# A change to a kernel

A Trainium2 kernel in raw Bass. Each change is traced through the code before it is run; then its result is given, and at the end why.

## The inputs

From the reference program:

~~~python
kernel_name = 'mk_recurrent_d2_jaxref_r4_5c9c62'
~~~

The reference program's inputs, by name, type and shape:

~~~text
L0_attn_x: float32 [8, 512, 256]
L0_attn_W_in: float32 [256, 64]
L0_attn_b_in: float32 [64]
L0_attn_W_gate: float32 [256, 256]
L0_attn_b_gate: float32 [256]
L0_attn_A: float32 [64, 64]
L0_attn_Bm: float32 [64, 64]
L0_attn_C: float32 [256, 64]
L0_attn_D: float32 [256, 64]
L0_attn_W_out: float32 [256, 256]
L0_attn_b_out: float32 [256]
L0_ffn_wf: float32 [256, 256]
L0_ffn_uf: float32 [256, 256]
L0_ffn_bf: float32 [256]
L0_ffn_wi: float32 [256, 256]
L0_ffn_ui: float32 [256, 256]
L0_ffn_bi: float32 [256]
L0_ffn_wc: float32 [256, 256]
L0_ffn_uc: float32 [256, 256]
L0_ffn_bc: float32 [256]
L0_ffn_wo: float32 [256, 256]
L0_ffn_uo: float32 [256, 256]
L0_ffn_bo: float32 [256]
L0_ffn_in_c: float32 [256]
L1_attn_W_key: float32 [256, 256]
L1_attn_W_query: float32 [256, 256]
L1_attn_W_value: float32 [256, 256]
L1_attn_W_proj: float32 [256, 256]
L1_ffn_prototypes: float32 [32, 256]
L1_ffn_B: float32 [32, 16, 256]
L1_ffn_A: float32 [32, 256, 16]
L1_ffn_bias: float32 [32, 256]
L1_ffn_temp: float32 []
~~~

## The kernel

This version passes the check below. Parts that the changes do not touch are left out, as marked.

~~~python
from contextlib import ExitStack
import concourse.bass as bass
from concourse import mybir
F32 = mybir.dt.float32
BF16 = mybir.dt.bfloat16
U32 = mybir.dt.uint32
ALU = mybir.AluOpType
ACT = mybir.ActivationFunctionType
AX = mybir.AxisListType
B, T, D = 8, 512, 256
ST = 64
P = 128
KT = D // P
NT = T // P
H, HD = 16, 16
NP, RANK = 32, 16
NR = NP * RANK
HALF = T // 2
HT = NT // 2
STEPS = T // B // 2
EPS = 1e-5
SPLIT = 3
PAIRS = [(0, 0), (0, 1), (0, 2), (1, 0), (1, 1), (2, 0)]
BLOCKS = [(0, 3), (3, 2), (5, 1)]
KS = len(PAIRS) * HD
# ... lines 26 to 30 left out
G = 4
GH = H // G
# ... lines 33 to 40 left out
LEAD = 6
# ... lines 42 to 45 left out
        self.sem, self.per, self.step, self.credit = handle, per, step, credit
    def at(self, it, n):
        return it * (self.per * self.step) + (n * self.step + self.credit)
def two_layers(nc, a, out):
    ctx = ExitStack()
    with ctx:
        def sb(name, shape, dt=F32):
            return ctx.enter_context(nc.sbuf_tensor(name, shape, dt))
        def sem(name):
            return ctx.enter_context(nc.semaphore(name))
# ... lines 56 to 65 left out
        HU = sb("HU", [P, B, T])
        w_cd = sb("w_cd", [P, D])
        w_out = sb("w_out", [P, KT, D])
        w_qk = sb("w_qk", [P, 2, KT, D])
# ... lines 70 to 75 left out
        ident = sb("ident", [P, P])
# ... lines 77 to 80 left out
        mhalf = sb("mhalf", [P, NT])
        eps = sb("eps", [P, NT])
        iota = sb("iota", [P, NP])
        ones = sb("ones", [P, P])
        p2 = sb("p2", [P, NP])
        ntemp = sb("ntemp", [P, 1])
        atemp = sb("atemp", [P, 1])
        bout = sb("bout", [P, D])
        UC = sb("UC", [P, NT, D])
# ... lines 90 to 92 left out
        XT = sb("XT", [P, KT, T])
        GT = sb("GT", [P, KT, T])
        WX = sb("WX", [P, NT, D])
        X1 = sb("X1", [P, NT, D])
        XNB = sb("XNB", [P, NT, D])
        YS = sb("YS", [P, KT, T])
        SG = sb("SG", [P, NT, D])
        S1 = sb("S1", [P, NT, D])
        XT1 = sb("XT1", [P, KT, T])
        QF = sb("QF", [P, 2 * KT, T])
        QB = sb("QB", [P, SPLIT, 2 * KT, T], BF16)
        OS = sb("OS", [P, T])
# ... lines 105 to 107 left out
        stb = sb("stb", [P, 2 * NT])
        amv = sb("amv", [P, B, HT, 2])
        abn = sb("abn", [P, B, HT, 6])
        minus = sb("minus", [P, NT])
        bnst = sb("bnst", [P, NT, 6])
        mv = sb("mv", [P, NT, 2])
        rst = sb("rst", [P, NT])
        mrs = sb("mrs", [P, NT])
        half1 = sb("half1", [P, 1])
        x2 = sb("x2", [P, NT])
# ... lines 118 to 130 left out
        AT = sb("AT", [P, NT, D])
# ... lines 132 to 153 left out
        w_uo = part(KT, D)
# ... lines 155 to 157 left out
        XB = part(2, KT, HALF)
        CT = part(KT, T)
# ... lines 160 to 168 left out
        ptsq = SG2[:, 0, 0:KT * NP].rearrange("p (a b) -> p a b", b=NP)
# ... lines 170 to 173 left out
        VA = part(NT, H, 32)
        R1 = YS[:, :, :].rearrange("p a b -> p (a b)").rearrange("p (t o) -> p t o", t=NT)
        bo = OS[:, 0:D]
        HMS = (HM, QF[:, 3, :])
        AO = QF[:, 0:KT, :]
        PS = ctx.enter_context(nc.psum_tensor("PS", [P, 8, 512], F32))
        ld_in = sem("ld_in")
        ld_w = sem("ld_w")
        ld_b = sem("ld_b")
        const = sem("const")
        init = sem("init")
# ... lines 185 to 204 left out
        b_xt = count("b_xt", 2)
        b_u = count("b_u", 2)
        b_ue = count("b_ue", 2)
        b_sx = [dcount(f"b_sx{e}", 1) for e in range(2)]
        a_ss = sem("a_ss")
        c_x = [dcount(f"c_x{n}", 1) for n in range(2)]
        c_u = [count(f"c_u{n}", 1) for n in range(2)]
# ... lines 212 to 216 left out
        c_c = count("c_c", 2 * 4, 5)
        c_hs = [count(f"c_hs{n}", n + 1) for n in range(2)]
        c_gs = dcount("c_gs", 2)
# ... lines 220 to 225 stand in the diff
        f_act = sem("f_act")
        f_set = sem("f_set")
        l_xt, l_gt, l_wx, l_x, l_st = (dcount(n, 1) for n in ("l_xt", "l_gt", "l_wx", "l_x", "l_st"))
        x_n = count("x_n", NT)
        y_mm = count("y_mm", KT)
        y_v = count("y_v", KT)
        y_p = count("y_p", 2)
        g_h = count("g_h", 1)
        p_xn = count("p_xn", 1)
        p_hq = count("p_hq", 1)
        g_t = count("g_t", 3)
        p_sg = count("p_sg", 1)
        s_mm = count("s_mm", 2)
        s_v = count("s_v", 2)
        s_p = count("s_p", 2)
        n_st = count("n_st", 2 * NT)
        n_rs = count("n_rs", 2)
        n_mr = count("n_mr", 2)
        n_xn = count("n_xn", NT)
        n_x2 = count("n_x2", NT)
        n_tr = count("n_tr", KT)
        n_xt = count("n_xt", KT)
        q_mm = count("q_mm", 4)
        q_e = count("q_e", 4)
        q_r = count("q_r", 4)
        q_1 = count("q_1", 2)
        q_2 = count("q_2", 2)
# ... lines 253 to 268 left out
        m_ld = [dcount(f"m_ld{n}", 2) for n in range(G)]
# ... lines 270 to 306 left out
        loads_b = [
            (w_uo, rows(a["uoT"])), (w_cd[0:ST, :], a["CT"]), (w_cd[ST:P, :], a["DT"]),
            (w_out[:, :, :], rows(a["W_out"])),
            (QF[:, 0, :].rearrange("p (k n) -> p k n", k=KT), rows(a["WqT"])),
            (QF[:, 1, :].rearrange("p (k n) -> p k n", k=KT), rows(a["WkT"])), (w_v[:, :, :], rows(a["WvT"])),
            (w_pr[:, :, :], rows(a["WpT"])), (w_b[:, :, :], rows(a["BT"])), (w_a[:, :, :], rows(a["AT"])),
# ... lines 313 to 317 left out
        def _(sp):
# ... lines 319 to 323 left out
            def hold():
                sp.sem_inc(carried, 1)
# ... lines 326 to 362 left out
            def pair(it, late, more):
                at = it + late * (B // 2)
                for e in range(2):
                    if not late:
                        if more:
                            sp.wait_ge(b_xn.sem, b_xn.at(it, e + 1))
                            hold()
                            load_late(it + 1, e)
                        save_late(it, e)
                    save_half(it, e, late)
                    sp.wait_ge(c_z.sem, c_z.at(at, 5 * (e + 1)))
                    hold()
                    if more:
                        load_half(it + 1, e, late)
                    else:
                        load_half(0, e, 1)
            with sp.Fori(0, B // 2 - 1) as it:
                pair(it, 0, True)
            for e in range(2):
                sp.wait_ge(b_sx[e].sem, b_sx[e].at(B // 2 - 1, 0))
            pair(B // 2 - 1, 0, False)
            for e in range(2):
                sp.wait_ge(b_sx[e].sem, b_sx[e].at(B // 2, 0))
# ... lines 386 to 393 stand in the diff
                hold()
                sp.wait_ge(p_sg.sem, p_sg.at(b, 0))
                hold()
                sp.wait_ge(x_n.sem, x_n.at(b, 0))
                sp.dma_start(XT[:, :, :], xt_d[one].rearrange("o p k t -> p (o k) t")).then_inc(l_xt.sem, 16)
                sp.dma_start(GT[:, :, :], gt_d[one].rearrange("o p k t -> p (o k) t")).then_inc(l_gt.sem, 16)
                sp.dma_start(WX[:, :, :], wx_d[one].rearrange("o p j d -> p (o j) d")).then_inc(l_wx.sem, 16)
                sp.dma_start(stb[:, :], st_d[one].rearrange("o p c -> p (o c)")).then_inc(l_st.sem, 16)
            def load_rows(b):
                sp.wait_ge(x_sv.sem, x_sv.at(b, 0))
                hold()
# ... lines 405 to 464 left out
                    load_operands(b + 1, 2, True)
            sp.wait_ge(c_gs.sem, c_gs.at(B // 2 + 1, 0))
            sp.wait_ge(c_ws.sem, c_ws.at(B // 2 + 1, 0))
# ... lines 468 to 473 stand in the diff
            sp.wait_ge(c_ws.sem, 16 * (2 * B + 1))
            load_gates(1)
            save_x1(0)
            load_rows(1)
# ... lines 478 to 483 stand in the diff
                stage1(b, True, True)
                stage2(b, True)
                stage3(b, True)
# ... lines 487 to 496 left out
        def _(pool):
# ... lines 498 to 566 left out
            with pool.Fori(0, B // 2) as it:
                pool.wait_ge(c_u[1].sem, c_u[1].at(it, 1))
# ... lines 569 to 571 left out
                pool.wait_ge(c_hs[0].sem, c_hs[0].at(it, 1))
                late_deviations(it, 1)
                pool.wait_ge(b_sc.sem, b_sc.at(it, 2))
                pool.wait_ge(b_ue.sem, b_ue.at(it, 2))
# ... lines 576 to 594 stand in the diff
            def gate_states(b):
                pool.wait_ge(y_v.sem, y_v.at(b, KT))
                pool.wait_ge(g_h.sem, g_h.at(b, 1))
                g_.tensor_tensor(YS[:, :, :], YS[:, :, :], GT[:, :, :], ALU.mult).then_inc(y_p.sem, 1)
                pool.wait_ge(y_p.sem, y_p.at(b, 1))
                g_.tensor_tensor(YS[:, :, :], YS[:, :, :], XT[:, :, :], ALU.add).then_inc(y_p.sem, 1)
            def add_bias(b):
                pool.wait_ge(x_n.sem, x_n.at(b, NT))
                g_.tensor_tensor(XNB[:, :, :], XNB[:, :, :],
                                 bout[:, :].unsqueeze(1).to_broadcast([P, NT, D]), ALU.add
                                 ).then_inc(p_xn.sem, 1)
            def gate_hidden(b):
                pool.wait_ge(g_t.sem, g_t.at(b, 3))
                g_.tensor_tensor(SG[:, :, :], SG[:, :, :], WX[:, :, :], ALU.mult).then_inc(p_sg.sem, 1)
            def residual(b):
                pool.wait_ge(p_sg.sem, p_sg.at(b, 1))
                pool.wait_ge(s_v.sem, s_v.at(b, 2))
                g_.tensor_tensor(S1[:, :, :], S1[:, :, :], SG[:, :, :], ALU.mult).then_inc(s_p.sem, 1)
# ... lines 613 to 627 stand in the diff
                                 near[:, :, :].rearrange("p a b -> p (a b)"), halves[:, :], ALU.pow
                                 ).then_inc(d_p.sem, 1)
            def stage1(b, more, more2):
                if more2:
                    add_final(b + 2)
# ... lines 633 to 635 left out
            def stage3(b, more2):
                if more2:
                    gate_hidden(b + 2)
                    gate_states(b + 2)
                    add_bias(b + 2)
            def stage0(b, more):
# ... lines 642 to 653 stand in the diff
            gate_states(1)
            add_bias(1)
            stage0(0, True)
            with pool.Fori(0, B - 2) as b:
# ... lines 658 to 664 left out
        def _(pe):
# ... lines 666 to 670 left out
            def turn_rows(bank, rows_of, done):
                for k in range(KT):
                    for j in range(HT):
                        mm = pe.transpose(PS[:, bank, k * HALF + j * P:k * HALF + (j + 1) * P],
                                          rows_of[:, j, k * P:(k + 1) * P], ident[:, :])
                mm.then_inc(done, 1)
            def project_in(bank, turned_rows, done):
                for k in range(KT):
                    mm = pe.matmul(PS[ST:P, bank, 0:HALF], w_in[:, k], turned_rows[:, k], start=(k == 0),
                                   stop=(k == KT - 1))
                mm.then_inc(done, 1)
            for i in range(B + 1):
# ... lines 683 to 686 left out
                    turn_rows(i % 4, xnp[i % 4], a_tr)
                if i:
                    pe.wait_ge(a_xt, i)
# ... lines 690 to 701 stand in the diff
                pe.wait_ge(b_xn.sem, b_xn.at(it, e + 1))
                pe.wait_ge(b_xt.sem, b_xt.at(it, e))
                turn_rows(5, xnp[e], b_tr.sem)
            def late_project(it, e):
# ... lines 706 to 712 stand in the diff
                    for k in range(KT):
                        work.append((PS[:, z, m * HALF:(m + 1) * HALF], w_x[:, z, k, m * P:(m + 1) * P],
                                     XB[:, n, k], m == k == 0, False, None, z, m))
                for z, m in gates:
                    for k in range(KT):
                        work.append((PS[:, z, m * HALF:(m + 1) * HALF], w_c[:, z, k, m * P:(m + 1) * P],
                                     CT[:, k, late * HALF:(late + 1) * HALF], False, k == KT - 1,
                                     c_z if m == k == 1 else None, z, m))
                for m in range(KT):
                    for k in range(KT):
                        work.append((PS[:, 3, m * HALF:(m + 1) * HALF], w_gate[:, k, m * P:(m + 1) * P],
# ... lines 724 to 731 left out
                for s, (o, lhs, rhs, first, last, done, z, m) in enumerate(work):
# ... lines 733 to 743 left out
                    if s == len(gates) * KT:
                        pe.wait_ge(c_c.sem, c_c.at(b, 4 * n))
                    mm = pe.matmul(o, lhs, rhs, start=first, stop=last, skip_group_check=True)
                    if done:
                        mm.then_inc(done.sem, 1)
                    if not late and s == 14:
# ... lines 750 to 770 stand in the diff
                return PS[:, bank + j // 2, j % 2 * D:(j % 2 + 1) * D]
            def mix(b, m, after):
                if m == 0 and after:
                    pe.wait_ge(e_v.sem, e_v.at(b - 2, 2))
                hu = HU[:, bass.ds(b, 1), :].rearrange("p o t -> p (o t)")
                pe.matmul(PS[:, 6 + m, :], w_cd[:, m * P:(m + 1) * P], hu, start=True, stop=True
                          ).then_inc(y_mm.sem, 1)
            def leave(b, n):
                if n == 0:
                    pe.wait_ge(w_e.sem, w_e.at(b, 0))
                    pe.wait_ge(h_e.sem, h_e.at(b, 0))
                    pe.wait_ge(y_p.sem, y_p.at(b, 2))
                for j in (2 * n, 2 * n + 1):
                    for k in range(KT):
                        mm = pe.matmul(tokens(6, j), YS[:, k, j * P:(j + 1) * P], w_out[:, k],
                                       start=(k == 0), stop=(k == KT - 1))
                mm.then_inc(s_mm.sem, 1)
            def normal_turn(b):
                pe.wait_ge(v_e.sem, v_e.at(b - 1, 2))
                pe.wait_ge(n_xn.sem, n_xn.at(b, NT))
                for k in range(KT):
                    for j in range(NT):
                        mm = pe.transpose(PS[:, 6 + k, j * P:(j + 1) * P], S1[:, j, k * P:(k + 1) * P],
                                          ident[:, :])
                    mm.then_inc(n_tr.sem, 1)
            def query_key(b, n):
                if n == 0:
                    pe.wait_ge(n_xt.sem, n_xt.at(b, KT))
                elif n > 1:
                    pe.wait_ge(q_r.sem, q_r.at(b, n - 1))
                for k in range(KT):
                    mm = pe.matmul(PS[:, 6 + n % 2, :], w_qk[:, n // 2, k, n % 2 * P:(n % 2 + 1) * P],
                                   XT1[:, k], start=(k == 0), stop=(k == KT - 1))
                mm.then_inc(q_mm.sem, 1)
            def distance(b):
                pe.wait_ge(q_r.sem, q_r.at(b, 3))
                for j in range(NT):
                    for k in range(KT):
                        mm = pe.matmul(PS[:, 6, j * NP:(j + 1) * NP], XT1[:, k, j * P:(j + 1) * P],
# ... lines 810 to 990 left out
            def stage3(b, more, more2):
                side = {0: [lambda: values(b, 2)], 2: [lambda: values_turn(b, 2)]}
                if more2:
                    side[1] = [lambda: mix(b + 2, 0, True)]
                    side[2].append(lambda: mix(b + 2, 1, True))
# ... lines 996 to 998 left out
                        side.setdefault(4 + j, []).append(lambda j=j: low_rank_turn(b + 1, j, more2))
                    side[8] = [lambda: weights_turn(b + 1)]
                stage(b, 3, side, (b + 1, 0) if more else None)
# ... lines 1002 to 1018 stand in the diff
            pe.wait_ge(init, 8)
            pe.wait_ge(q_r.sem, q_r.at(0, 4))
            pe.wait_ge(d_v.sem, d_v.at(0, 1))
            for m in range(KT):
                mix(1, m, False)
# ... lines 1024 to 1027 left out
            pe.wait_ge(y_v.sem, y_v.at(1, 2))
# ... lines 1029 to 1050 left out
        def _(act):
            s_ = nc.scalar
# ... lines 1053 to 1056 left out
            for i in range(B + 1):
# ... lines 1058 to 1060 left out
                if i:
                    act.wait_ge(a_u, i)
                    s_.activation(HU[ST:P, i - 1, 0:HALF], PS[ST:P, 4 + (i - 1) % 2, 0:HALF], ACT.Identity,
                                  bias=b_in[ST:P, 0:1]).then_inc(a_ue, 1)
            act.wait_ge(ld_w, 16 * len(loads))
            s_.mul(b_z[:, 0:2], b_z[:, 0:2], 0.5).then_inc(act_init, 1)
            s_.mul(b_z[:, 3], b_z[:, 3], 0.5).then_inc(act_init, 1)
# ... lines 1068 to 1070 left out
            def take_turned(it, e):
                act.wait_ge(b_tr.sem, b_tr.at(it, e + 1))
                act.wait_ge(b_sx[e].sem, b_sx[e].at(it, 0))
                s_.copy(xtl[e], PS[:, 5, :].rearrange("p (k t) -> p k t", k=KT)).then_inc(b_xt.sem, 1)
            def take_inputs(it, e):
# ... lines 1076 to 1082 stand in the diff
                    nxt = (step + 1) % (2 * STEPS)
                    if s == 0:
                        act.wait_ge(c_hs[n].sem, c_hs[n].at(b, 0))
                    s_.activation(HB[0:ST, nxt], PS[0:ST, 7, 0:B], ACT.Tanh).then_inc(c_h.sem, 1)
                    if s in tasks:
                        z, m = tasks[s]
                        if m == 0:
                            act.wait_ge(c_z.sem, c_z.at(b, 5 * n + z + 1))
                            if z < 3:
                                act.wait_ge(c_c.sem, c_c.at(b, 4 * n))
                            else:
                                act.wait_ge(c_gs.sem, c_gs.at(b, n))
                        dst = TG[:, z, m] if z < 3 else GS[:, m]
                        s_.activation(dst, PS[:, z, m * HALF:(m + 1) * HALF], ACT.Tanh,
                                      bias=b_z[:, z, m:m + 1], scale=(1.0 if z == 2 else 0.5)
                                      ).then_inc(c_t.sem, 1)
                    if not late and s == 16:
# ... lines 1100 to 1110 stand in the diff
            def normal_again(b, half):
                if half == 0:
                    act.wait_ge(l_st.sem, l_st.at(b, 1))
                    act.wait_ge(l_x.sem, l_x.at(b, 1))
                    act.wait_ge(s_v.sem, s_v.at(b, 0))
                for j in (2 * half, 2 * half + 1):
                    s_.activation(XNB[:, j], X1[:, j], ACT.Identity, scale=stb[:, j:j + 1],
                                  bias=stb[:, NT + j:NT + j + 1]).then_inc(x_n.sem, 1)
            def hidden(b, n):
                if n == 0:
                    act.wait_ge(p_hq.sem, p_hq.at(b, 1))
                    s_.activation(WX[:, :, :], WX[:, :, :], ACT.Tanh).then_inc(g_t.sem, 1)
                elif n == 1:
                    act.wait_ge(g_t.sem, g_t.at(b, 1))
                    act.wait_ge(s_p.sem, s_p.at(b, 0))
                    act.wait_ge(n_x2.sem, n_x2.at(b, 0))
                    s_.activation(SG[:, :, :], WX[:, :, :], ACT.Tanh, scale=0.5).then_inc(g_t.sem, 1)
                else:
                    act.wait_ge(g_t.sem, g_t.at(b, 2))
                    s_.activation(SG[:, :, :], SG[:, :, :], ACT.Identity, scale=0.5, bias=half1[:, 0:1]
                                  ).then_inc(g_t.sem, 1)
            def open_gate(b):
                act.wait_ge(l_gt.sem, l_gt.at(b, 1))
                s_.activation(GT[:, :, :], GT[:, :, :], ACT.Identity, scale=0.5, bias=half1[:, 0:1]
                              ).then_inc(g_h.sem, 1)
            def normalise(b, upto):
                act.wait_ge(n_mr.sem, n_mr.at(b, 2))
                for j in range(upto):
                    s_.activation(S1[:, j], X1[:, j], ACT.Identity, scale=rst[:, j:j + 1],
                                  bias=mrs[:, j:j + 1]).then_inc(n_xn.sem, 1)
# ... lines 1141 to 1155 left out
            def take_normal(b, upto):
                act.wait_ge(v_mm.sem, v_mm.at(b, 0))
                for k in range(upto):
                    act.wait_ge(n_tr.sem, n_tr.at(b, k + 1))
                    s_.copy(XT1[:, k], PS[:, 6 + k, :]).then_inc(n_xt.sem, 1)
            def square(b, half):
                act.wait_ge(n_xn.sem, n_xn.at(b, NT))
                for j in (2 * half, 2 * half + 1):
                    s_.activation(SG[:, j], S1[:, j], ACT.Square, accum_out=x2[:, j:j + 1]
                                  ).then_inc(n_x2.sem, 1)
            def take_query_key(b, n):
                if n == 0:
                    act.wait_ge(q_st.sem, q_st.at(b, 0))
                act.wait_ge(q_mm.sem, q_mm.at(b, n + 1))
                s_.copy(QB[:, 0, n], PS[:, 6 + n % 2, :]).then_inc(q_e.sem, 1)
            def middle(b, c):
                act.wait_ge(q_r.sem, q_r.at(b, KT * (c + 1)))
                s_.copy(QB[:, 1, c * KT:(c + 1) * KT], QF[:, c * KT:(c + 1) * KT]).then_inc(q_1.sem, 1)
# ... lines 1174 to 1256 left out
            def stage3(b, more, more2):
                side = {1: [lambda: take_values(b, 2)]}
                if more2:
                    side[0] = [lambda: hidden(b + 2, 2)]
                    side[2] = [lambda: normal_again(b + 2, 0)]
                    side[3] = [lambda: normal_again(b + 2, 1)]
                if more:
                    side[6] = [lambda: maxima_high(b + 1, 0)]
                    side[7] = [lambda: take_maxima(b + 1, 0)]
                    for j in range(NT):
                        side.setdefault(4 + j, []).append(lambda j=j: take_low_rank(b + 1, j))
# ... lines 1268 to 1286 stand in the diff
                hidden(1, n)
            for half in range(2):
                normal_again(1, half)
# ... lines 1290 to 1313 left out
        def _(dve):
# ... lines 1315 to 1318 left out
            def hold():
                v_.memset(scratch[:, :], 0.0)
            v_.memset(HB[0:ST, 0], 0.0)
            v_.memset(w_ab[:, ST:], 0.0).then_inc(init, 1)
            def aggregate(st, b, base, parts, to):
                dve.wait_ge(st.sem, st.at(b, base + NT))
                hold()
                for j in range(NT):
                    v_.bn_aggr(to[:, j], parts[:, j]).then_inc(st.sem, 1)
# ... lines 1328 to 1358 left out
            def normalise_late(it, e):
# ... lines 1360 to 1369 left out
                for j in range(HT):
                    mm = v_.tensor_scalar(xnp[e][:, j], xin[e][:, j], amv[:, e, j, 0:1],
                                          est[:, e, 0, j:j + 1], ALU.subtract, ALU.mult)
                mm.then_inc(b_xn.sem, 1)
            def half(b, n, late):
# ... lines 1375 to 1380 left out
                dve.wait_ge(c_c.sem, c_c.at(b, 4 * n + 2))
                v_.tensor_tensor(c, c, CA, ALU.add).then_inc(c_c.sem, 1)
                dve.wait_ge(c_c.sem, c_c.at(b, 4 * n + 3))
                v_.tensor_scalar(c, c, 0.5, None, ALU.mult).then_inc(c_c.sem, 1)
                dve.wait_ge(c_z.sem, c_z.at(b, 5 * n + 5))
                dve.wait_ge(c_ws.sem, c_ws.at(b, n))
                v_.tensor_copy(WS, PS[:, 4, :].rearrange("p (j d) -> p j d", d=D)).then_inc(c_w.sem, 1)
            with dve.Fori(0, B // 2) as it:
                for n in range(2):
                    normalise_late(it, n)
# ... lines 1391 to 1408 stand in the diff
                dve.wait_ge(y_mm.sem, y_mm.at(b, m + 1))
                v_.tensor_tensor(YS[:, m], PS[:, 6 + m, :], XT[:, m], ALU.subtract).then_inc(y_v.sem, 1)
            def left(b, n):
                if n == 0:
                    dve.wait_ge(p_xn.sem, p_xn.at(b, 1))
                dve.wait_ge(s_mm.sem, s_mm.at(b, n + 1))
                v_.tensor_tensor(S1[:, 2 * n:2 * n + 2], PS[:, 6 + n, :].rearrange("p (j d) -> p j d", d=D),
                                 XNB[:, 2 * n:2 * n + 2], ALU.add).then_inc(s_v.sem, 1)
            def gather_statistics(b):
                dve.wait_ge(s_p.sem, s_p.at(b, 2))
# ... lines 1419 to 1422 left out
            def remainder(b, n):
                if n == 0:
                    dve.wait_ge(z_mm.sem, z_mm.at(b - 1, 0))
                    dve.wait_ge(q_1.sem, q_1.at(b, 0))
                    dve.wait_ge(h_t.sem, h_t.at(b, 0))
                dve.wait_ge(q_e.sem, q_e.at(b, n + 1))
                v_.tensor_tensor(QF[:, n], PS[:, 6 + n % 2, :], QB[:, 0, n], ALU.subtract).then_inc(q_r.sem, 1)
            def last(b, c):
                dve.wait_ge(q_1.sem, q_1.at(b, c + 1))
                v_.tensor_tensor(QB[:, 2, c * KT:(c + 1) * KT], QF[:, c * KT:(c + 1) * KT],
                                 QB[:, 1, c * KT:(c + 1) * KT], ALU.subtract).then_inc(q_2.sem, 1)
# ... lines 1434 to 1582 left out
            def stage3(b, more, more2):
                side = {6: [lambda: divide(b, 2)]}
                if more2:
                    side[4] = [lambda: mixed(b + 2, 0)]
                    side[6].insert(0, lambda: mixed(b + 2, 1))
                if more:
                    side[8] = [lambda: weigh(b + 1, 0)]
                    side[10] = [lambda: weigh(b + 1, 1), lambda: weigh(b + 1, 2)]
                    stage(side, (b + 1, 0))
# ... lines 1592 to 1629 stand in the diff
            for m in range(KT):
                mixed(1, m)
            choose(0)
            dve.wait_ge(f_set, 2)
# ... lines 1634 to 1695 left out
~~~

## The check

Each version is built for the chip and then run in the instruction-level simulator with its race detector on. The run must end, and the outputs must be finite and agree with the reference within bounds. A version can fail by a data race, a semaphore race, a deadlock, NaN or inf, wrong values, a read of memory that it has not written, or a refusal by the build. The simulator fills memory that was never written with NaN and refuses most reads of bytes that still belong to an earlier tile.

## Change 1, to the kernel above

~~~diff
--- before.py
+++ after.py
@@ -220,6 +220,16 @@
         c_ws = dcount("c_ws", 2)
         f_p2 = sem("f_p2")
         f_y = sem("f_y")
+        f_pp = sem("f_pp")
+        f_u = sem("f_u")
+        f_w = sem("f_w")
+        f_t = sem("f_t")
+        f_s = sem("f_s")
+        f_rs = sem("f_rs")
+        f_mr = sem("f_mr")
+        f_tr = sem("f_tr")
+        f_xt = sem("f_xt")
+        f_q = sem("f_q")
         w_p = sem("w_p")
         f_e = sem("f_e")
         f_pe = sem("f_pe")
@@ -386,8 +396,7 @@
             sp.wait_ge(b_sc.sem, b_sc.at(B // 2, 0))
             sp.dma_start(st_d.rearrange("b p c -> p b c"), sst[:, :, :, :].rearrange("p b c j -> p b (c j)")
                          ).then_inc(a_ss, 16)
-            with sp.Fori(0, B // 2 - 1) as it:
-                pair(it, 1, True)
+            pair(0, 1, True)
             def load_gates(b):
                 one = bass.ds(b, 1)
                 sp.wait_ge(y_p.sem, y_p.at(b, 0))
@@ -468,6 +477,8 @@
             sp.wait_ge(a_ss, 16)
             load_gates(0)
             load_rows(0)
+            with sp.Fori(1, B // 2 - 1) as it:
+                pair(it, 1, True)
             save_half(B // 2 - 1, 0, 1)
             save_half(B // 2 - 1, 1, 1)
             sp.wait_ge(c_gs.sem, 16 * (2 * B + 1))
@@ -478,6 +489,8 @@
             for n in range(SPLIT):
                 save_operands(0, n)
             for g in range(G):
+                if g == 2:
+                    sp.wait_ge(m_ld[0].sem, m_ld[0].at(0, 2))
                 load_operands(0, g, False)
             stage0(0, True, first=True)
             with sp.Fori(0, B - 2) as b:
@@ -576,19 +589,27 @@
                 give_inputs(it + 1, 0)
                 keep_states(it, 1)
                 give_inputs(it + 1, 1)
+            pool.wait_ge(c_u[1].sem, c_u[1].at(B // 2, 1))
+            g_.memset(VA[:, :, :, :], 0.0).then_inc(f_set, 1)
+            pool.wait_ge(f_set, 1)
+            g_.memset(VA[:, :, :, HD:HD + 1], 1.0).then_inc(f_set, 1)
+            pool.wait_ge(f_set, 2)
             with pool.Fori(B // 2, B - 1) as it:
                 for n in range(2):
                     keep_states(it, n)
                     give_inputs(it + 1, n)
+            pool.wait_ge(c_u[1].sem, c_u[1].at(B - 1, 1))
+            pool.wait_ge(n_st.sem, n_st.at(0, NT))
+            g_.tensor_tensor(rst[:, 0:HT], mv[:, 0:HT, 1], eps[:, 0:HT], ALU.add).then_inc(f_rs, 1)
+            g_.tensor_tensor(mrs[:, 0:HT], mv[:, 0:HT, 0], minus[:, 0:HT], ALU.mult).then_inc(f_mr, 1)
+            pool.wait_ge(f_rs, 1)
+            g_.tensor_tensor(rst[:, 0:HT], rst[:, 0:HT], mhalf[:, 0:HT], ALU.pow).then_inc(f_rs, 1)
+            pool.wait_ge(f_rs, 2)
+            pool.wait_ge(f_mr, 1)
+            g_.tensor_tensor(mrs[:, 0:HT], mrs[:, 0:HT], rst[:, 0:HT], ALU.mult).then_inc(f_mr, 1)
+            pool.wait_ge(f_mr, 2)
             for n in range(2):
                 keep_states(B - 1, n, 1)
-            pool.wait_ge(f_pe, 1)
-            pool.wait_ge(f_act, 1)
-            pool.wait_ge(c_gs.sem, 16 * (2 * B + 1))
-            pool.wait_ge(c_ws.sem, 16 * (2 * B + 1))
-            g_.memset(VA[:, :, :, :], 0.0).then_inc(f_set, 1)
-            pool.wait_ge(f_set, 1)
-            g_.memset(VA[:, :, :, HD:HD + 1], 1.0).then_inc(f_set, 1)
             def add_final(b):
                 pool.wait_ge(l_wx.sem, l_wx.at(b, 1))
                 g_.tensor_tensor(WX[:, :, :], WX[:, :, :], UC[:, :, :], ALU.add).then_inc(p_hq.sem, 1)
@@ -613,15 +634,16 @@
                 pool.wait_ge(s_p.sem, s_p.at(b, 1))
                 pool.wait_ge(l_x.sem, l_x.at(b, 1))
                 g_.tensor_tensor(X1[:, :, :], X1[:, :, :], S1[:, :, :], ALU.add).then_inc(s_p.sem, 1)
-            def deviations(b):
+            def deviations(b, start=0):
+                of = slice(start, NT)
                 pool.wait_ge(n_st.sem, n_st.at(b, 2 * NT))
-                g_.tensor_tensor(rst[:, :], mv[:, :, 1], eps[:, :], ALU.add).then_inc(n_rs.sem, 1)
-                g_.tensor_tensor(mrs[:, :], mv[:, :, 0], minus[:, :], ALU.mult).then_inc(n_mr.sem, 1)
+                g_.tensor_tensor(rst[:, of], mv[:, of, 1], eps[:, of], ALU.add).then_inc(n_rs.sem, 1)
+                g_.tensor_tensor(mrs[:, of], mv[:, of, 0], minus[:, of], ALU.mult).then_inc(n_mr.sem, 1)
                 pool.wait_ge(n_rs.sem, n_rs.at(b, 1))
-                g_.tensor_tensor(rst[:, :], rst[:, :], mhalf[:, :], ALU.pow).then_inc(n_rs.sem, 1)
+                g_.tensor_tensor(rst[:, of], rst[:, of], mhalf[:, of], ALU.pow).then_inc(n_rs.sem, 1)
                 pool.wait_ge(n_mr.sem, n_mr.at(b, 1))
                 pool.wait_ge(n_rs.sem, n_rs.at(b, 2))
-                g_.tensor_tensor(mrs[:, :], mrs[:, :], rst[:, :], ALU.mult).then_inc(n_mr.sem, 1)
+                g_.tensor_tensor(mrs[:, of], mrs[:, of], rst[:, of], ALU.mult).then_inc(n_mr.sem, 1)
             def roots(b):
                 pool.wait_ge(d_v.sem, d_v.at(b, 5))
                 g_.tensor_tensor(near[:, :, :].rearrange("p a b -> p (a b)"),
@@ -642,12 +664,11 @@
                 if more:
                     residual(b + 1)
                     deviations(b + 1)
+            pool.wait_ge(c_hs[1].sem, c_hs[1].at(B, 0))
+            pool.wait_ge(ld_b, 16 * len(loads_b))
+            deviations(0, HT)
             pool.wait_ge(f_e, 2)
-            pool.wait_ge(ld_b, 16 * len(loads_b))
-            add_final(0)
-            add_bias(0)
-            gate_hidden(0)
-            deviations(0)
+            pool.wait_ge(q_2.sem, q_2.at(0, 2))
             add_final(1)
             roots(0)
             gate_hidden(1)
@@ -690,12 +711,6 @@
                     if i >= 3:
                         pe.wait_ge(a_ue, i - 2)
                     project_in(4 + (i - 1) % 2, xtp[i - 1], a_u)
-            for n in range(LEAD):
-                pe.matmul(PS[:, 6, :], ident[:, :], XB[:, n % 2].rearrange("p k t -> p (k t)"),
-                          start=True, stop=True)
-            for n in range(2):
-                pe.wait_ge(c_u[n].sem, c_u[n].at(0, 1))
-                pe.wait_ge(c_x[n].sem, c_x[n].at(0, 1))
             pe.wait_ge(init, 2)
             pe.wait_ge(ld_w, 16 * len(loads))
             def late_turn(it, e):
@@ -706,7 +721,7 @@
                 pe.wait_ge(b_xt.sem, b_xt.at(it, e + 1))
                 pe.wait_ge(b_ue.sem, b_ue.at(it, e))
                 project_in(6, xtl[e], b_u.sem)
-            def half(b, n, late, it):
+            def half(b, n, late, it, side={}):
                 work = []
                 gates = [(z, m) for z in range(3) for m in range(KT)]
                 for z, m in gates:
@@ -750,21 +765,83 @@
                         late_turn(it, n)
                     if not late and s == 19:
                         late_project(it, n)
-            for late in range(2):
-                with pe.Fori(0, B // 2) as it:
-                    for n in range(2):
-                        half(it + late * (B // 2), n, late, it)
-            pe.wait_ge(init, 3)
-            for k in range(KT):
-                pe.matmul(PS[:, 5, 0:NP], ones[:, :], ptsq[:, k], start=(k == 0), stop=(k == KT - 1))
-            pe.wait_ge(ld_b, 16 * len(loads_b))
+                    if s in side:
+                        side[s]()
+            for n in range(2):
+                pe.wait_ge(c_u[n].sem, c_u[n].at(0, 1))
+                pe.wait_ge(c_x[n].sem, c_x[n].at(0, 1))
+            for n in range(LEAD):
+                pe.matmul(PS[:, 6, :], ident[:, :], XB[:, n % 2].rearrange("p k t -> p (k t)"),
+                          start=True, stop=True)
+            with pe.Fori(0, B // 2) as it:
+                for n in range(2):
+                    half(it, n, 0, it)
+            with pe.Fori(B // 2, B - 1) as it:
+                for n in range(2):
+                    half(it, n, 1, it)
+            def prototype_lengths():
+                pe.wait_ge(init, 3)
+                pe.wait_ge(b_xt.sem, b_xt.at(B // 2, 0))
+                pe.wait_ge(b_ue.sem, b_ue.at(B // 2, 0))
+                for k in range(KT):
+                    mm = pe.matmul(PS[:, 6, 0:NP], ones[:, :], ptsq[:, k], start=(k == 0), stop=(k == KT - 1))
+                mm.then_inc(f_pp, 1)
+            def cell_out(bank, of):
+                for j in of:
+                    for k in range(KT):
+                        mm = pe.matmul(PS[:, bank, j % 2 * D:(j % 2 + 1) * D], CT[:, k, j * P:(j + 1) * P],
+                                       w_uo[:, k], start=(k == 0), stop=(k == KT - 1))
+                return mm
+            def early_cell_out():
+                pe.wait_ge(ld_b, 16 * len(loads_b))
+                pe.wait_ge(c_c.sem, c_c.at(B // 2, 0))
+                cell_out(5, range(HT)).then_inc(f_u, 1)
+            def half_mix(n):
+                for m in range(KT):
+                    mm = pe.matmul(PS[:, 6, m * HALF:(m + 1) * HALF], w_cd[:, m * P:(m + 1) * P],
+                                   HU[:, 0, n * HALF:(n + 1) * HALF], start=True, stop=True)
+                mm.then_inc(y_mm.sem, 1)
+            def early_mix():
+                pe.wait_ge(f_p2, 1)
+                for n in range(2):
+                    pe.wait_ge(c_hs[n].sem, c_hs[n].at(B // 2, 0))
+                half_mix(0)
+            def half_leave(bank, n):
+                pe.wait_ge(y_p.sem, y_p.at(0, n + 1))
+                for j in (2 * n, 2 * n + 1):
+                    for k in range(KT):
+                        mm = pe.matmul(PS[:, bank, j % 2 * D:(j % 2 + 1) * D], YS[:, k, j * P:(j + 1) * P],
+                                       w_out[:, k], start=(k == 0), stop=(k == KT - 1))
+                mm.then_inc(s_mm.sem, 1)
+            def early_leave():
+                pe.wait_ge(f_e, 1)
+                half_leave(5, 0)
+            def early_turn():
+                pe.wait_ge(n_xn.sem, n_xn.at(0, HT))
+                for k in range(KT):
+                    for j in range(HT):
+                        mm = pe.transpose(PS[:, 6, k * HALF + j * P:k * HALF + (j + 1) * P],
+                                          S1[:, j, k * P:(k + 1) * P], ident[:, :])
+                mm.then_inc(f_tr, 1)
+            def half_query_key(bank, p, n):
+                for m in range(KT):
+                    for k in range(KT):
+                        mm = pe.matmul(PS[:, bank, m * HALF:(m + 1) * HALF], w_qk[:, p, k, m * P:(m + 1) * P],
+                                       XT1[:, k, n * HALF:(n + 1) * HALF], start=(k == 0), stop=(k == KT - 1))
+                mm.then_inc(q_mm.sem, 1)
+            def early_query():
+                pe.wait_ge(w_p, 2)
+                pe.wait_ge(s_v.sem, s_v.at(0, 1))
+                pe.wait_ge(f_xt, 1)
+                half_query_key(5, 0, 0)
+            def early_key():
+                half_query_key(6, 1, 0)
+            half(B - 1, 0, 1, None, {1: prototype_lengths, 2: early_cell_out, 6: early_mix, 13: early_leave})
+            half(B - 1, 1, 1, None, {5: early_turn, 9: early_query, 11: early_key})
             pe.wait_ge(c_c.sem, 8 * B + c_c.credit)
             pe.wait_ge(c_t.sem, 16 * B + c_t.credit)
-            for j in range(NT):
-                for k in range(KT):
-                    mm = pe.matmul(PS[:, j // 2, j % 2 * D:(j % 2 + 1) * D], CT[:, k, j * P:(j + 1) * P],
-                                   w_uo[:, k], start=(k == 0), stop=(k == KT - 1))
-            mm.then_inc(f_pe, 1)
+            cell_out(0, range(HT, NT)).then_inc(f_pe, 1)
+            pe.wait_ge(q_r.sem, q_r.at(0, 2))
             for n in range(2):
                 pe.wait_ge(c_hs[n].sem, c_hs[n].at(B, 0))
             def tokens(bank, j):
@@ -1002,17 +1079,21 @@
             def fill(n):
                 for _ in range(n):
                     pe.matmul(PS[:, 5, 0:D], ident[:, :], w_out[:, 0], start=True, stop=True)
-            for m in range(KT):
-                mix(0, m, False)
-            pe.wait_ge(f_p2, 1)
+            half_mix(1)
             fill(FILL[0])
-            for n in range(2):
-                leave(0, n)
+            half_leave(7, 1)
             fill(FILL[1])
-            normal_turn(0)
-            pe.wait_ge(w_p, 2)
-            for n in range(4):
-                query_key(0, n)
+            pe.wait_ge(y_v.sem, y_v.at(0, 2))
+            pe.wait_ge(n_xn.sem, n_xn.at(0, NT))
+            for k in range(KT):
+                for j in range(HT, NT):
+                    mm = pe.transpose(PS[:, 6, k * HALF + (j - HT) * P:k * HALF + (j - HT + 1) * P],
+                                      S1[:, j, k * P:(k + 1) * P], ident[:, :])
+                mm.then_inc(n_tr.sem, 1)
+            pe.wait_ge(n_xt.sem, n_xt.at(0, KT))
+            half_query_key(6, 0, 1)
+            pe.wait_ge(s_v.sem, s_v.at(0, 2))
+            half_query_key(7, 1, 1)
             distance(0)
             pe.wait_ge(f_e, 2)
             pe.wait_ge(f_p2, 1)
@@ -1076,7 +1157,7 @@
                 act.wait_ge(b_u.sem, b_u.at(it, e + 1))
                 s_.activation(HU[ST:P, bass.ds(2 * it + e, 1), HALF:].rearrange("p o t -> p (o t)"),
                               PS[ST:P, 6, 0:HALF], ACT.Identity, bias=b_in[ST:P, 0:1]).then_inc(b_ue.sem, 1)
-            def half(b, n, late, it):
+            def half(b, n, late, it, side={}):
                 for s in range(STEPS):
                     step = n * STEPS + s
                     act.wait_ge(c_mm.sem, c_mm.at(b, step + 1))
@@ -1100,11 +1181,23 @@
                         take_turned(it, n)
                     if not late and s == 22:
                         take_inputs(it, n)
+                    if s in side:
+                        side[s]()
             act.wait_ge(a_sx, 16 * B)
-            for late in range(2):
-                with act.Fori(0, B // 2) as it:
-                    for n in range(2):
-                        half(it + late * (B // 2), n, late, it)
+            with act.Fori(0, B // 2) as it:
+                for n in range(2):
+                    half(it, n, 0, it)
+            with act.Fori(B // 2, B - 1) as it:
+                for n in range(2):
+                    half(it, n, 1, it)
+            def early_hidden():
+                act.wait_ge(f_w, 1)
+                s_.activation(WX[:, 0:HT], WX[:, 0:HT], ACT.Tanh).then_inc(f_t, 1)
+            def early_gate():
+                act.wait_ge(f_t, 1)
+                s_.activation(SG[:, 0:HT], WX[:, 0:HT], ACT.Tanh, scale=0.5).then_inc(f_t, 1)
+            half(B - 1, 0, 1, None, {8: early_hidden, 10: early_gate})
+            half(B - 1, 1, 1, None)
             act.wait_ge(c_h.sem, 2 * STEPS * B + 1)
             act.wait_ge(c_t.sem, 16 * B + c_t.credit)
             act.sem_inc(f_act, 1)
@@ -1268,19 +1361,32 @@
                     side[8] = [lambda: take_weights(b + 1)]
                 stage(b, 3, side)
             act.wait_ge(init, 8)
-            open_gate(0)
-            for half in range(2):
-                normal_again(0, half)
-            for n in range(3):
-                hidden(0, n)
-            normalise(0, 2)
-            take_normal(0, 1)
-            for half in range(2):
-                square(0, half)
-            for n in range(4):
-                take_query_key(0, n)
-            middle(0, 0)
-            middle(0, 1)
+            def early_square(n):
+                act.wait_ge(n_xn.sem, n_xn.at(0, 2 * (n + 1)))
+                act.wait_ge(s_p.sem, s_p.at(0, n + 1))
+                for j in (2 * n, 2 * n + 1):
+                    s_.activation(SG[:, j], S1[:, j], ACT.Square, accum_out=x2[:, j:j + 1]
+                                  ).then_inc(n_x2.sem, 1)
+            early_square(0)
+            act.wait_ge(p_hq.sem, p_hq.at(0, 1))
+            s_.activation(WX[:, HT:], WX[:, HT:], ACT.Tanh).then_inc(g_t.sem, 1)
+            act.wait_ge(g_t.sem, g_t.at(0, 1))
+            for j in range(HT, NT):
+                s_.activation(SG[:, j], WX[:, j], ACT.Tanh, scale=0.5).then_inc(g_t.sem, 1)
+            act.wait_ge(n_mr.sem, n_mr.at(0, 2))
+            s_.activation(S1[:, 2], X1[:, 2], ACT.Identity, scale=rst[:, 2:3], bias=mrs[:, 2:3]
+                          ).then_inc(n_xn.sem, 1)
+            act.wait_ge(n_tr.sem, n_tr.at(0, 1))
+            s_.copy(XT1[:, 0, HALF:], PS[:, 6, 0:HALF]).then_inc(n_xt.sem, 1)
+            for c in range(2):
+                act.wait_ge(q_mm.sem, q_mm.at(0, 3 + c))
+                s_.copy(QB[:, 0, c * KT:(c + 1) * KT, HALF:], PS[:, 6 + c, :].rearrange("p (k t) -> p k t", k=KT)
+                        ).then_inc(q_e.sem, 1)
+            for c in range(2):
+                act.wait_ge(q_r.sem, q_r.at(0, 3 + c))
+                s_.copy(QB[:, 1, c * KT:(c + 1) * KT, HALF:], QF[:, c * KT:(c + 1) * KT, HALF:]
+                        ).then_inc(q_1.sem, 1)
+            early_square(1)
             open_gate(1)
             second_odds(0)
             for n in range(3):
@@ -1391,18 +1497,93 @@
                     half(it, n, 0)
             v_.memset(K6[KS:P, :, :], 1.0).then_inc(init, 1)
             v_.memset(wmt[:, :, :], 0.0).then_inc(init, 1)
-            with dve.Fori(B // 2, B) as it:
+            with dve.Fori(B // 2, B - 2) as it:
                 for n in range(2):
                     half(it, n, 1)
+            half(B - 2, 0, 1)
             dve.wait_ge(ld_b, 16 * len(loads_b))
             for n in range(2):
                 v_.tensor_copy(w_qk[:, n].rearrange("p k (d h) -> p k d h", h=H),
                                QF[:, n, :].rearrange("p (k h d) -> p k d h", k=KT, h=H)).then_inc(w_p, 1)
-            dve.wait_ge(f_pe, 1)
-            v_.tensor_copy(p2[:, :], PS[:, 5, 0:NP]).then_inc(f_p2, 1)
-            for n in range(2):
-                v_.tensor_tensor(UC[:, 2 * n:2 * n + 2], PS[:, n, :].rearrange("p (j d) -> p j d", d=D),
-                                 bo[:, :].unsqueeze(1).to_broadcast([P, 2, D]), ALU.add).then_inc(f_e, 1)
+            dve.wait_ge(l_gt.sem, l_gt.at(0, 1))
+            v_.tensor_scalar(GT[:, :, :], GT[:, :, :], 0.5, 0.5, ALU.mult, ALU.add).then_inc(g_h.sem, 1)
+            dve.wait_ge(l_st.sem, l_st.at(0, 1))
+            dve.wait_ge(l_x.sem, l_x.at(0, 1))
+            for j in range(NT):
+                v_.tensor_scalar(XNB[:, j], X1[:, j], stb[:, j:j + 1], stb[:, NT + j:NT + j + 1], ALU.mult, ALU.add
+                                 ).then_inc(x_n.sem, 1)
+            dve.wait_ge(x_n.sem, x_n.at(0, NT))
+            v_.tensor_tensor(XNB[:, :, :], XNB[:, :, :], bout[:, :].unsqueeze(1).to_broadcast([P, NT, D]), ALU.add
+                             ).then_inc(p_xn.sem, 1)
+            half(B - 2, 1, 1)
+            def on_tokens(bank):
+                return PS[:, bank, :].rearrange("p (j d) -> p j d", d=D)
+            def on_channels(bank):
+                return PS[:, bank, :].rearrange("p (k t) -> p k t", k=KT)
+            def gated_input(n):
+                to = slice(n * HALF, (n + 1) * HALF)
+                dve.wait_ge(y_mm.sem, y_mm.at(0, n + 1))
+                dve.wait_ge(l_xt.sem, l_xt.at(0, 1))
+                v_.tensor_tensor(YS[:, :, to], on_channels(6), XT[:, :, to], ALU.subtract).then_inc(y_v.sem, 1)
+                dve.wait_ge(y_v.sem, y_v.at(0, n + 1))
+                dve.wait_ge(g_h.sem, g_h.at(0, 1))
+                v_.tensor_tensor(YS[:, :, to], YS[:, :, to], GT[:, :, to], ALU.mult).then_inc(f_y, 1)
+                dve.wait_ge(f_y, 2 * n + 1)
+                v_.tensor_tensor(YS[:, :, to], YS[:, :, to], XT[:, :, to], ALU.add).then_inc(y_p.sem, 1)
+            def gated_rows(bank, n):
+                of = slice(n * HT, (n + 1) * HT)
+                dve.wait_ge(p_xn.sem, p_xn.at(0, 1))
+                dve.wait_ge(s_mm.sem, s_mm.at(0, n + 1))
+                v_.tensor_tensor(S1[:, of], on_tokens(bank), XNB[:, of], ALU.add).then_inc(s_v.sem, 1)
+                dve.wait_ge(s_v.sem, s_v.at(0, n + 1))
+                v_.scalar_tensor_tensor(out=S1[:, of], in0=S1[:, of], scalar=0.5, in1=SG[:, of], op0=ALU.mult,
+                                        op1=ALU.mult).then_inc(f_y, 1)
+                dve.wait_ge(f_y, 2 * n + 2)
+                v_.tensor_tensor(X1[:, of], X1[:, of], S1[:, of], ALU.add).then_inc(s_p.sem, 1)
+                dve.wait_ge(s_p.sem, s_p.at(0, n + 1))
+                hold()
+                for j in range(n * HT, (n + 1) * HT):
+                    v_.bn_stats(bnst[:, j], X1[:, j]).then_inc(n_st.sem, 1)
+                dve.wait_ge(n_st.sem, n_st.at(0, NT * n + HT))
+                hold()
+                for j in range(n * HT, (n + 1) * HT):
+                    v_.bn_aggr(mv[:, j], bnst[:, j]).then_inc(n_st.sem, 1)
+            dve.wait_ge(f_pp, 1)
+            v_.tensor_copy(p2[:, :], PS[:, 6, 0:NP]).then_inc(f_p2, 1)
+            dve.wait_ge(f_u, 1)
+            v_.tensor_tensor(UC[:, 0:HT], on_tokens(5), bo[:, :].unsqueeze(1).to_broadcast([P, HT, D]), ALU.add
+                             ).then_inc(f_e, 1)
+            dve.wait_ge(f_e, 1)
+            dve.wait_ge(l_wx.sem, l_wx.at(0, 1))
+            v_.tensor_tensor(WX[:, 0:HT], WX[:, 0:HT], UC[:, 0:HT], ALU.add).then_inc(f_w, 1)
+            gated_input(0)
+            v_.tensor_tensor(WX[:, HT:], WX[:, HT:], bo[:, :].unsqueeze(1).to_broadcast([P, HT, D]), ALU.add
+                             ).then_inc(f_w, 1)
+            dve.wait_ge(f_t, 2)
+            v_.scalar_tensor_tensor(out=SG[:, 0:HT], in0=SG[:, 0:HT], scalar=1.0, in1=WX[:, 0:HT], op0=ALU.add,
+                                    op1=ALU.mult).then_inc(f_s, 1)
+            dve.wait_ge(f_s, 1)
+            gated_rows(5, 0)
+            half(B - 1, 0, 1)
+            dve.wait_ge(f_mr, 2)
+            for j in range(HT):
+                v_.tensor_scalar(S1[:, j], X1[:, j], rst[:, j:j + 1], mrs[:, j:j + 1], ALU.mult, ALU.add
+                                 ).then_inc(n_xn.sem, 1)
+            dve.wait_ge(f_tr, 1)
+            v_.tensor_copy(XT1[:, :, 0:HALF], on_channels(6)).then_inc(f_xt, 1)
+            for c in range(2):
+                of = slice(c * KT, (c + 1) * KT)
+                dve.wait_ge(q_mm.sem, q_mm.at(0, c + 1))
+                v_.tensor_copy(QB[:, 0, of, 0:HALF], on_channels(5 + c)).then_inc(q_e.sem, 1)
+                dve.wait_ge(q_e.sem, q_e.at(0, c + 1))
+                v_.tensor_tensor(QF[:, of, 0:HALF], on_channels(5 + c), QB[:, 0, of, 0:HALF], ALU.subtract
+                                 ).then_inc(q_r.sem, 1)
+                dve.wait_ge(q_r.sem, q_r.at(0, c + 1))
+                v_.tensor_copy(QB[:, 1, of, 0:HALF], QF[:, of, 0:HALF]).then_inc(f_q, 1)
+                dve.wait_ge(f_q, 2 * c + 1)
+                v_.tensor_tensor(QB[:, 2, of, 0:HALF], QF[:, of, 0:HALF], QB[:, 1, of, 0:HALF], ALU.subtract
+                                 ).then_inc(f_q, 1)
+            half(B - 1, 1, 1)
             def mixed(b, m):
                 if m == 0:
                     dve.wait_ge(l_xt.sem, l_xt.at(b, 1))
@@ -1592,38 +1773,31 @@
                     weigh(b + 1, 3)
                 else:
                     stage(side, None)
-            dve.wait_ge(f_p2, 1)
-            for m in range(KT):
-                mixed(0, m)
-                dve.wait_ge(y_v.sem, y_v.at(0, m + 1))
-                dve.wait_ge(g_h.sem, g_h.at(0, 1))
-                v_.tensor_tensor(YS[:, m], YS[:, m], GT[:, m], ALU.mult).then_inc(f_y, 1)
-                dve.wait_ge(f_y, m + 1)
-                v_.tensor_tensor(YS[:, m], YS[:, m], XT[:, m], ALU.add).then_inc(y_p.sem, 1)
+            dve.wait_ge(f_pe, 1)
+            dve.wait_ge(f_w, 2)
+            v_.tensor_tensor(WX[:, HT:], on_tokens(0), WX[:, HT:], ALU.add).then_inc(p_hq.sem, 1)
+            gated_input(1)
+            v_.tensor_tensor(UC[:, HT:], on_tokens(0), bo[:, :].unsqueeze(1).to_broadcast([P, HT, D]), ALU.add
+                             ).then_inc(f_e, 1)
+            dve.wait_ge(g_t.sem, g_t.at(0, 3))
+            v_.scalar_tensor_tensor(out=SG[:, HT:], in0=SG[:, HT:], scalar=1.0, in1=WX[:, HT:], op0=ALU.add,
+                                    op1=ALU.mult).then_inc(p_sg.sem, 1)
             dve.wait_ge(p_sg.sem, p_sg.at(0, 1))
-            dve.wait_ge(l_x.sem, l_x.at(0, 1))
-            for n in range(2):
-                of = slice(2 * n, 2 * n + 2)
-                left(0, n)
-                dve.wait_ge(s_v.sem, s_v.at(0, n + 1))
-                v_.tensor_tensor(S1[:, of], S1[:, of], SG[:, of], ALU.mult).then_inc(f_y, 1)
-                dve.wait_ge(f_y, KT + n + 1)
-                v_.tensor_tensor(X1[:, of], X1[:, of], S1[:, of], ALU.add).then_inc(s_p.sem, 1)
-                dve.wait_ge(s_p.sem, s_p.at(0, n + 1))
-                hold()
-                for j in (2 * n, 2 * n + 1):
-                    v_.bn_stats(bnst[:, j], X1[:, j]).then_inc(n_st.sem, 1)
-            aggregate(n_st, 0, 0, bnst, mv)
+            gated_rows(7, 1)
             dve.wait_ge(n_mr.sem, n_mr.at(0, 2))
-            for j in (2, 3):
-                v_.tensor_scalar(S1[:, j], X1[:, j], rst[:, j:j + 1], mrs[:, j:j + 1], ALU.mult, ALU.add
-                                 ).then_inc(n_xn.sem, 1)
+            v_.tensor_scalar(S1[:, 3], X1[:, 3], rst[:, 3:4], mrs[:, 3:4], ALU.mult, ALU.add).then_inc(n_xn.sem, 1)
             dve.wait_ge(n_tr.sem, n_tr.at(0, 2))
-            v_.tensor_copy(XT1[:, 1], PS[:, 7, :]).then_inc(n_xt.sem, 1)
-            for n in range(4):
-                remainder(0, n)
-            last(0, 0)
-            last(0, 1)
+            v_.tensor_copy(XT1[:, 1, HALF:], PS[:, 6, HALF:]).then_inc(n_xt.sem, 1)
+            for c in range(2):
+                of = slice(c * KT, (c + 1) * KT)
+                dve.wait_ge(q_e.sem, q_e.at(0, 3 + c))
+                v_.tensor_tensor(QF[:, of, HALF:], on_channels(6 + c), QB[:, 0, of, HALF:], ALU.subtract
+                                 ).then_inc(q_r.sem, 1)
+            for c in range(2):
+                of = slice(c * KT, (c + 1) * KT)
+                dve.wait_ge(q_1.sem, q_1.at(0, c + 1))
+                v_.tensor_tensor(QB[:, 2, of, HALF:], QF[:, of, HALF:], QB[:, 1, of, HALF:], ALU.subtract
+                                 ).then_inc(q_2.sem, 1)
             take_distance(0)
             distance(0)
             odds_apart(0)
~~~

### Trace

1. The diff, hunk by hunk.
- Semaphores: ten new plain ones, `f_pp` to `f_q`.
- SP: the late `pair` loop is split; `pair(0, 1, True)` runs first, `Fori(1, 3)` moves behind `load_gates(0)` and `load_rows(0)`; a wait on `m_ld[0]` is added at g == 2.
- Pool: the `VA` memsets move ahead of the late loop; four waits (`f_pe`, `f_act`, `c_gs`, `c_ws`) go; `rst`/`mrs` for tiles 0:2 are computed early; `deviations` gains `start`; `add_final(0)`, `add_bias(0)`, `gate_hidden(0)` go.
- PE: warm-up moves behind the `c_u`/`c_x` waits; batch 7 is peeled with side work in banks 5 and 6; the second half uses banks 0, 6, 7.
- ACT: batch 7 peeled; tanh of `WX`, `SG` in halves; copies into `XT1`, `QB`.
- DVE: batches 6 and 7 peeled; takes over `GT`, `XNB`, `UC`, `WX`, `YS`, `S1`, `X1`, `QF`, `QB` for batch 0.

2. Counts for batch 0 (HT = 2, NT = 4). `y_mm` 2, `y_v` 2, `y_p` 2, `s_mm` 2, `s_v` 2, `s_p` 2, `x_n` 4, `p_xn`, `g_h`, `p_hq`, `p_sg` 1 each, `g_t` 1+2 = 3, `n_st` 4+4 = 8, `n_xn` 2+1+1 = 4, `n_x2` 4, `n_tr` 2, `n_xt` 2, `q_mm`, `q_e`, `q_r` 2+2 = 4, `q_1` 2, `q_2` 2. Each equals its declared per-batch count. `f_y` runs 1, 2, 3, 4 against waits `2 * n + 1` and `2 * n + 2`.

3. Cycle in the peeled batch? PE half(7,0) needs at s=6 `f_p2` and at s=13 `f_e` ≥ 1 and `y_p` ≥ 1; DVE supplies them after `f_pp` (s=1), `f_u` (s=2), `y_mm` (s=6), all before its half(7,0). ACT step 8 needs `f_w` ≥ 1, which depends only on s=2. PE's `c_c.at(7, 0)` wait at s=12 needs DVE half(6,1), issued before all this. DVE `gated_rows(5, 0)` needs `s_mm` 1 from s=13 and `f_t` 2 from ACT step 10. Pool waits for `n_st` 4 before `keep_states(7, 0)`, while ACT needs `c_hs[1].at(7, 0)` at n=1, a value from batch 6. DVE waits `f_mr` ≥ 2, PE half(7,1) s=5 waits `n_xn` 2. The printed chain has no loop; `c_mm` prerequisites and the `c_hs` credits are left out.

4. Bank 6, first half. `prototype_lengths` waits `b_ue.at(4, 0)`, after the last ACT read. DVE copies to `p2` on `f_pp`; `early_mix` waits `f_p2`. DVE reads the mix (`y_v` 1), then `y_p` 1 follows, which PE meets in `half_leave(5, 0)` before `early_turn`. `early_key` follows `early_query`'s `f_xt` wait. `half_mix(1)` follows `q_r.at(0, 2)`. Every reuse has its wait.

5. Bank 5. `early_cell_out` follows the `b_xt.at(4, 0)` wait; `early_leave` waits `f_e` ≥ 1; `early_query` waits `s_v.at(0, 1)`; `fill` follows `q_r.at(0, 2)`. The two groups per bank run one after the other, so the second `start` clears bits only of a finished group.

6. Bank 6 × quadrant, second half. The Trainium skill, "PSUM — Partial Sum Buffer", states that two engines on one bank and quadrant collide even at disjoint columns. PE writes columns 0:256 for k=0, increments `n_tr` to 1, then writes 256:512 of the same bank for k=1. ACT has `act.wait_ge(n_tr.sem, n_tr.at(0, 1))` followed by `s_.copy(XT1[:, 0, HALF:], PS[:, 6, 0:HALF])`. Does anything hold the k=1 transposes until that copy ends? PE's next wait, `n_xt.at(0, KT)`, comes after them. In the passing code `normal_turn` used bank `6 + k`, so the two never shared a bank. DVE's `PS[:, 6, HALF:]` read on `n_tr` 2 is likewise unordered against ACT's read. All 128 partitions are involved. This is an unordered bank conflict on every schedule.

7. Banks 6 and 7 afterwards. `half_query_key(6, 0, 1)` waits `n_xt` 2; ACT copies on `q_mm` 3, DVE subtracts on `q_e` 3; bank 7 waits `s_v` 2. `distance(0)` waits `q_r` 3. These reads are serialised. Bank 0: `cell_out(0, ...)` follows the `c_t` total; DVE reads on `f_pe`. Before that, `half_leave(7, 1)` writes bank 7, which the recurrence reads as `PS[0:ST, 7, 0:B]`; the last such read is covered only through `c_t` or `c_hs.at(B, 0)`, whose producers are left out.

8. `n_xn` from two engines. After `n_mr` 2, ACT (tile 2) and DVE (tile 3) each add 1, taking 2 to 4. Printed waits are at 2 and 4; the wait at 2 in `early_turn` and `early_square(0)` precedes the producers by program order. No printed wait sits at 3. `n_xt` is waited only at 2. These are unambiguous.

9. `early_square(0)` writes `SG[:, 0:2]` after `s_p` 1, which follows the DVE read of `SG` through `f_y` 2. `early_square(1)` waits `s_p` 2. Pool's `gate_hidden(1)` follows `hidden(1, ·)`, which waits `n_x2.at(1, 0)`. `add_final(1)` reads `UC` after `f_e` 2. Ordered.

10. Moved early accesses. `load_gates(0)` and `load_rows(0)` now run during late batches 5 to 7 instead of after them, writing `XT`, `GT`, `WX`, `stb`, `X1`. They read `gt_d[0]`, `wx_d[0]`, whose late halves come from `save_half` in `pair(0, 1, True)`; the SP waits `c_gs.at(5, 0)`, `c_ws.at(5, 0)` stand before them. Whether `WX` of batch 0 is complete then depends on `save_half`, left out. `VA = part(NT, H, 32)` is carved out by `part`; its memset now waits only for `c_u[1].at(4, 1)`; whether it aliases anything is left out.

11. `QF` reuse. DVE reads `QF[:, 0:2]` into `w_qk` (`w_p`), and later writes `QF[:, 0:2, 0:HALF]` after `q_mm` 1, which follows `w_p` 2. For c=1 DVE writes `QF[:, 2:4, 0:HALF]` during batch 7, n=1. `HMS = (HM, QF[:, 3, :])` names that row. If `keep_states` or the recurrence uses `HMS[1]`, this is an earlier conflict; those lines are left out. `bo = OS[:, 0:D]` is read by DVE after `ld_b`.

12. Legality. Each DVE instruction has at most one PSUM input; bf16 writes go to SBUF; Pool touches no PSUM; no space is added. `f_q` is waited only at 1 and 3, and the final increment precedes later readers through `q_2`, issued later on DVE.

13. Weighing. The counts agree and no printed cycle exists. The bank 6 conflict of step 6 stands on printed lines: PE write against ACT read, and ACT read against DVE read, with no wait between them. It holds on every schedule, though the columns are disjoint, so it is reported only if the detector tracks by bank. The aliasing questions of steps 10 and 11 would also be data races. The forecast is a data race, first at the bank 6 transposes read by ACT on `n_tr` 1.

Verdict before the run: it fails with a data race (chance of passing: 30 in 100).

### Result

The version failed with a data race.

~~~text
PsumBankConflict: PSUM bank conflict (core 0): Activation READ(PS) and the earlier PE WRITE(PS) both use PSUM bank 6, partitions 0-31, and nothing orders them: the earlier instruction is PE instruction #1181 and engine Activation is only synchronized with PE instructions through #1179.
Prior Instruction I-2266 :  PE Matmult out=[dt.float32@PS_set+3456:[[4096, 128], [1, 128]]] in=[dt.float32@ident_set:[[128, 128], [1, 128]], dt.float32@S1_set+896:[[1024, 128], [1, 128]]] start_tensor_calc=True stop_tensor_calc=True is_transpose=True tile_size=(128, 128) tile_position=(0, 0)  update:S[n_tr]++1
Current Instruction I-5042 : ACT TensorCopy wait:S[n_tr]>=2 out=[dt.float32@XT1_set+256:[[1024, 128], [1, 256]]] in=[dt.float32@PS_set+3072:[[4096, 128], [1, 256]]]  update:S[n_xt]++1
~~~

## Trying a fix

Step 6 found it: ACT's `n_tr` 1 wait (S[n_tr]>=2 in the message) covers PE #1179, not #1181, the k=1 transpose at PS+3456, bank 6. Sending k=1 to bank 7 also parts DVE's read from ACT's; bank 7 is free by `n_xn` NT.

~~~diff
--- before.py
+++ after.py
@@ -1088,5 +1088,5 @@
             for k in range(KT):
                 for j in range(HT, NT):
-                    mm = pe.transpose(PS[:, 6, k * HALF + (j - HT) * P:k * HALF + (j - HT + 1) * P],
+                    mm = pe.transpose(PS[:, 6 + k, (j - HT) * P:(j - HT + 1) * P],
                                       S1[:, j, k * P:(k + 1) * P], ident[:, :])
                 mm.then_inc(n_tr.sem, 1)
@@ -1788,5 +1788,5 @@
             v_.tensor_scalar(S1[:, 3], X1[:, 3], rst[:, 3:4], mrs[:, 3:4], ALU.mult, ALU.add).then_inc(n_xn.sem, 1)
             dve.wait_ge(n_tr.sem, n_tr.at(0, 2))
-            v_.tensor_copy(XT1[:, 1, HALF:], PS[:, 6, HALF:]).then_inc(n_xt.sem, 1)
+            v_.tensor_copy(XT1[:, 1, HALF:], PS[:, 7, 0:HALF]).then_inc(n_xt.sem, 1)
             for c in range(2):
                 of = slice(c * KT, (c + 1) * KT)
~~~

PE and ACT now meet only in bank 6, and PE and DVE only in bank 7, each read behind its own `n_tr` count. `gated_rows(7, 1)` has read bank 7 before tile 3's `n_xn`, and `half_query_key(7, 1, 1)` follows `n_xt` 2. No count changes. What remains is a later fault hidden by this one, in batch 0's tail or the left-out stages; a pass is more likely than not. Chance of passing: 73 in 100.

The patched version passed the check.

The pass confirms that bank 7 is free when the k=1 transposes write it and that neither the k=1 transposes nor DVE's read now meets ACT's read in one bank; the patched version was not run on a chip. The patch cures the fault, adds no wait and keeps the change. It leaves `s_v.at(0, 2)` in place, which the `n_xn` wait already implies. The forecast's "PE and DVE only in bank 7" and "PE and ACT now meet only in bank 6" hold for these transposes alone: later DVE subtracts from `on_channels(6 + c)` and ACT copies `PS[:, 6 + c, :]`, each in both banks.

## Why change 1 failed

The rule is in the Trainium skill, "PSUM — Partial Sum Buffer": two engines must not touch one bank × quadrant at once, whatever the columns. Before the change `normal_turn` wrote bank `6 + k`, so ACT's early wait met the other group only in another bank. By that page an overlap on a chip raises `PSUM_COLLISION` and can return wrong reads (not run).

The trace in hindsight. Step 6 decided it and named the reported pair. Its second fault, DVE's `PS[:, 6, HALF:]` read against ACT's read, is absent from the patched version, where DVE reads bank 7.

Step 1 says that DVE takes over `UC`, `YS`, `X1` and `QF`; it already wrote them for batch 0 before the change. Step 3 says that `f_w` ≥ 1 depends only on s=2; DVE also waits for `l_wx` before that increment. Step 7's "Before that" cannot refer to bank 0: `half_leave(7, 1)` stands after `cell_out(0, ...)` in PE's program.

Step 8 says the `n_xn` waits at 2 precede the producers "by program order"; that holds only for ACT's wait and ACT's increment, and the others are ordered by a chain through `s_mm`, `g_t`, `n_st` and `n_mr`. Step 7 says the producers of `c_t` are left out, but ACT's `then_inc(c_t.sem, 1)` is printed; `tasks`, which places it, is not. Step 10 says the loads used to run after late batches 5 to 7; before the change they followed a loop whose last `c_z` wait is for batch 6, and stood ahead of the `save_half` calls of batch 7.

The message settles step 13's doubt: the detector tracks by bank. Steps 3, 7, 10 and 11 rested on left-out lines; the patched version keeps those accesses, so the simulator raises none of them.

To carry over. When a change packs outputs that had separate PSUM banks into column ranges of one bank, check that each ACT or DVE read is ordered, before or after, against every PE write to that bank × quadrant and against the other engine's accesses there. A semaphore increment per column range does not by itself give that order.
